# A change to a kernel

A Trainium2 kernel in raw Bass. Each change is traced through the code before it is run; then its result is given, and at the end why.

## The kernel

This version passes the check below. Parts that the changes do not touch are left out, as marked.

~~~python
from contextlib import ExitStack
import concourse.bass as bass
from concourse import mybir
F32 = mybir.dt.float32
F32R = mybir.dt.float32r
BF16 = mybir.dt.bfloat16
I32 = mybir.dt.int32
ALU = mybir.AluOpType
ACT = mybir.ActivationFunctionType
AX_X = mybir.AxisListType.X
P = 128
UNROLL = 4
# ... lines 13 to 15 left out
        self.slot = offset % UNROLL
        self.half = offset % 2
    def times(self, size, add=0):
# ... lines 19 to 24 left out
    def has(self, back):
        return not isinstance(self.loop, int) or self.offset >= back
class Count:
    def __init__(self, sem, per=1):
        self.sem, self.per, self.base = sem, per, 0
    def upto(self, tile, back=0):
        return tile.times(self.per, self.base + self.per * (1 - back))
    def all(self, n):
        return self.base + self.per * n
    def close(self, n):
        self.base += self.per * n
class Slots:
    def __init__(self, sems):
        self.sems, self.bases = sems, [0] * UNROLL
    def sem(self, tile):
        return self.sems[tile.slot]
# ... lines 41 to 44 left out
    def close(self, n):
        self.bases = [v for _, v in self.used(n)]
def in_steps(eng, n, stages):
    deepest = max(lag for lag, _ in stages)
    first = -(-(deepest + UNROLL) // UNROLL)
    last = n // UNROLL
    def straight(steps):
        for s in steps:
            for lag, stage in stages:
                if 0 <= s - lag < n:
                    stage(Tile(0, s - lag))
    if last - first < 2:
        straight(range(n + deepest))
        return
    straight(range(first * UNROLL))
    with eng.Fori(first, last) as i:
        for j in range(UNROLL):
            for lag, stage in stages:
                stage(Tile(i, j - lag))
    straight(range(last * UNROLL, n + deepest))
def build(nc, x, src, dst, edge_weight, w_self0, b_self0, w_neigh0, b_neigh0, gamma, beta,
          w_self1, b_self1, w_neigh1, b_neigh1, w_neigh2, w_qkv, out):
    N, D = x.shape
    E = src.shape[0]
    DC = D // P
    NT = -(-N // P)
    NREST = N - (NT - 1) * P
    ET = -(-E // P)
    EP = ET * P
    ER = E // ET
    HEADS = 8
    FH = D // HEADS
    PAD_NODE = NT * P - 1
    NOWHERE = 4 * EP
    EPS = 1e-5
    BIG = 3.0e38
    assert ER * ET == E and ER <= P and PAD_NODE >= N and D == DC * P and NT <= P and NT * P < 32768
# ... lines 82 to 88 stand in the diff
        def sb(name, shape, dt, where=ctx):
            return where.enter_context(nc.sbuf_tensor(name, shape, dt))
        def pb(name, shape, dt, where):
            return where.enter_context(nc.psum_tensor(name, shape, dt))
        def sem(name):
            return ctx.enter_context(nc.semaphore(name))
# ... lines 95 to 102 left out
        node_idx = sb("node_idx", [P, NT], I32)
# ... lines 104 to 107 left out
        pool_steps = sem("pool_steps")
# ... lines 109 to 112 left out
        def weight_split_steps(where, jobs):
# ... lines 114 to 116 left out
            def load(sp):
                for k, (w, _) in enumerate(jobs):
                    sp.dma_start(stage[:, k], w.rearrange("(c p) n -> p c n", p=P)).then_inc(weight_landed, 16)
            def high(act):
                act.wait_ge(weight_landed, 16 * (base + len(jobs)))
                for k, (_, slot) in enumerate(jobs):
                    nc.scalar.activation(w_hi[slot][:], stage[:, k], ACT.Copy).then_inc(weight_hi_done, 1)
            def low(dve):
# ... lines 125 to 129 left out
        with ExitStack() as ph:
# ... lines 131 to 161 left out
            junk = sb("junk_prep", [P, 3, P], F32, ph)
# ... lines 163 to 172 left out
            p_misc = pb("p_misc", [P, 512], F32, ph)
# ... lines 174 to 198 left out
            rows_in = sem("rows_in")
# ... lines 200 to 204 left out
            def _(sp):
# ... lines 206 to 209 left out
                sp.dma_start(src_all_i[:], src.partition_broadcast(P)).then_inc(edges_in, 16)
# ... lines 211 to 225 left out
                sp.dma_start(same_run[:], same_run_row[0, :].partition_broadcast(P)).then_inc(rows_in, 16)
                sp.wait_ge(rows_in, 16)
            @block.gpsimd
            def _(pool):
                nc.gpsimd.iota(iota_i[:], [[1, P]], base=0, channel_multiplier=0).then_inc(iotas, 1)
                nc.gpsimd.iota(iota_part_i[:], [[0, 1]], base=0, channel_multiplier=1).then_inc(iotas, 1)
                def pick(t):
# ... lines 233 to 240 left out
                    pool.sem_inc(pool_steps, 1)
# ... lines 242 to 246 left out
            def _(act):
# ... lines 248 to 255 left out
            def _(dve):
# ... lines 257 to 290 left out
                def add_hist(t):
# ... lines 292 to 294 left out
                    nc.vector.tensor_tensor(hist[:, bass.ds(t.times(P, P), P)], p_hist[t.half][:],
                                            hist[:, bass.ds(t.times(P), P)], ALU.add).then_inc(hist_sum.sem, 1)
                in_steps(dve, ET, [(0, one_hot), (2, add_hist)])
                total = hist[:, ET * P:(ET + 1) * P]
                dve.wait_ge(hist_sum.sem, hist_sum.all(ET))
# ... lines 300 to 311 left out
                def make_table(t):
                    if t.has(2):
                        dve.wait_ge(looked.sem, looked.upto(t, 2))
                    nc.vector.tensor_tensor(table[:, t.half, 0:P], base[:], hist[:, bass.ds(t.times(P), P)],
                                            ALU.add).then_inc(table_done.sem, 1)
                def rank(t):
# ... lines 318 to 321 left out
                    nc.vector.scalar_tensor_tensor(junk[:, 0, :], same.rearrange("p q o -> p (q o)"), rec[:, column, 0],
                                                   earlier[:], ALU.is_equal, ALU.mult, accum_out=rank_b[:, column])
                    at = bass.ds(t.times(P), P)
                    dve.wait_ge(looked.sem, looked.upto(t))
                    nc.vector.scalar_tensor_tensor(junk[:, 1, :], p_look[t.half][:, 0:P], 1.0, hot_lo[:, at],
                                                   ALU.mult, ALU.mult, accum_out=rank_a[:, column])
                    nc.vector.scalar_tensor_tensor(junk[:, 2, :], p_look[t.half][:, P:2 * P], 1.0, hot_lo[:, at],
                                                   ALU.mult, ALU.mult, accum_out=rec[:, column, 3])\
                        .then_inc(ranked.sem, 1)
                in_steps(dve, ET, [(0, make_table), (2, rank)])
                dve.wait_ge(ranked.sem, ranked.all(ET))
# ... lines 333 to 339 stand in the diff
                    .then_inc(rows_ready, 1)
                nc.vector.tensor_copy(src_t[:], back[:, 1:P + 1, 0]).then_inc(rows_ready, 1)
                for f in range(3):
                    last = nc.vector.tensor_copy(col_t[:, f, :], back[:, 1:P + 1, f + 1])
                last.then_inc(rows_ready, 1)
                dve.wait_ge(cols_mm, 1)
                nc.vector.tensor_copy(src_at[:], p_misc[:, 256:256 + ET])
                nc.vector.tensor_scalar(src_idx[:], p_misc[:, 256:256 + ET], float(N - 1), None, ALU.min)
                nc.vector.tensor_copy(dst_idx[:], p_misc[:, 256 + ET:256 + 2 * ET])
                nc.vector.tensor_copy(weight_at[:], p_misc[:, 256 + 2 * ET:256 + 3 * ET])
                link(nc.vector.tensor_scalar(invdeg_at[:], p_misc[:, 256 + 3 * ET:256 + 4 * ET], 1.0, None, ALU.max))
                nc.vector.reciprocal(invdeg_at[:], invdeg_at[:]).then_inc(cols_ready, 1)
            @block.tensor
            def _(pe):
# ... lines 354 to 380 left out
                nc.tensor.transpose(p_misc[:, 128:256], last_pos[:], ident[:]).then_inc(nodes_mm, 1)
# ... lines 382 to 386 left out
        gathered = slots("gathered")
        gathered2 = slots("gathered2")
        index_picked = Count(sem("index_picked"))
        scaled = Count(sem("scaled"))
        turned = Count(sem("turned"))
        summed = Count(sem("summed"))
        high_done = Count(sem("high_done"))
        low_done = Count(sem("low_done"))
        product_done = Count(sem("product_done"))
        rows_done = Count(sem("rows_done"))
# ... lines 397 to 402 stand in the diff
        y_done = Count(sem("y_done"))
        x_plus_beta = Count(sem("x_plus_beta"))
        scaled_gamma = Count(sem("scaled_gamma"))
        y2_done = Count(sem("y2_done"))
        class Norm:
            def __init__(self, name):
                self.mean = Count(sem(f"{name}_mean"))
                self.squares = Count(sem(f"{name}_squares"))
                self.std = Count(sem(f"{name}_std"))
                self.rstd = Count(sem(f"{name}_rstd"))
                self.scale = Count(sem(f"{name}_scale"))
                self.applied = Count(sem(f"{name}_applied"))
            def close(self, n):
                for count in (self.mean, self.squares, self.std, self.rstd, self.scale, self.applied):
                    count.close(n)
        norm_inner = Norm("inner")
        norm_outer = Norm("outer")
        SUM, NEG_MEAN, SQUARES, STD, RSTD, SHIFT = range(6)
        def norm_steps(norm, y, y_ready, stats, junk, target, target_free):
            def mean(dve, t):
                dve.wait_ge(y_ready.sem, y_ready.upto(t))
                nc.vector.tensor_scalar(stats[:, t.slot, NEG_MEAN:NEG_MEAN + 1], stats[:, t.slot, SUM:SUM + 1],
                                        -1.0 / D, None, ALU.mult).then_inc(norm.mean.sem, 1)
            def squares(act, t):
                act.wait_ge(norm.mean.sem, norm.mean.upto(t))
                nc.scalar.activation(junk[:, t.half, :], y[:, t.slot, :], ACT.Square,
                                     bias=stats[:, t.slot, NEG_MEAN:NEG_MEAN + 1],
                                     accum_out=stats[:, t.slot, SQUARES:SQUARES + 1]).then_inc(norm.squares.sem, 1)
            def std(act, t):
                act.wait_ge(norm.squares.sem, norm.squares.upto(t))
                nc.scalar.activation(stats[:, t.slot, STD:STD + 1], stats[:, t.slot, SQUARES:SQUARES + 1], ACT.Sqrt,
                                     bias=eps[:, 0:1], scale=1.0 / D).then_inc(norm.std.sem, 1)
            def scale(dve, t):
                dve.wait_ge(norm.std.sem, norm.std.upto(t))
                nc.vector.reciprocal(stats[:, t.slot, RSTD:RSTD + 1], stats[:, t.slot, STD:STD + 1])\
                    .then_inc(norm.rstd.sem, 1)
                dve.wait_ge(norm.rstd.sem, norm.rstd.upto(t))
                nc.vector.tensor_tensor(stats[:, t.slot, SHIFT:SHIFT + 1], stats[:, t.slot, NEG_MEAN:NEG_MEAN + 1],
                                        stats[:, t.slot, RSTD:RSTD + 1], ALU.mult).then_inc(norm.scale.sem, 1)
            def apply(act, t):
                act.wait_ge(norm.scale.sem, norm.scale.upto(t))
                target_free(act, t)
                nc.scalar.activation(target(t), y[:, t.slot, :], ACT.Identity,
                                     bias=stats[:, t.slot, SHIFT:SHIFT + 1],
                                     scale=stats[:, t.slot, RSTD:RSTD + 1]).then_inc(norm.applied.sem, 1)
            return mean, squares, std, scale, apply
        def pick_index(pool, cur, indices, t):
            nc.gpsimd.tensor_copy(cur[:, t.slot:t.slot + 1], indices[:, bass.ds(t.times(1), 1)])\
                .then_inc(index_picked.sem, 1)
            pool.wait_ge(index_picked.sem, index_picked.upto(t))
            pool.sem_inc(pool_steps, 1)
        def split_product(bank, hi, lo, slot, w_cols=slice(None)):
            for c in range(DC):
                for a, w in ((hi, w_hi), (hi, w_lo), (lo, w_hi)):
                    last = nc.tensor.matmul(bank, a[:, c, :], w[slot][:, c, w_cols],
# ... lines 458 to 460 left out
        def edge_phase(layer, x_dram, slot, biases, jobs):
            by_weight, by_degree = layer == 2, layer == 0
            with ExitStack() as ph:
                e = sb(f"e{layer}", [P, UNROLL, D], F32, ph)
                cur = sb(f"cur_e{layer}", [P, UNROLL], I32, ph)
                hi = sb(f"edge_hi{layer}", [P, 2, DC, P], F32R, ph)
                lo = sb(f"edge_lo{layer}", [P, 2, DC, P], F32R, ph)
                rows = sb(f"rows{layer}", [P, UNROLL, D], F32, ph)
                bias_in = sb(f"bias_in_e{layer}", [P, 2, D], F32, ph)
                bias = sb(f"bias_e{layer}", [P, D], F32, ph)
                turned_bank = [pb(f"pt_e{layer}{k}", [P, DC, P], F32, ph) for k in range(2)]
                sums = sb(f"sums{layer}", [P, 2, DC, P], F32, ph)
                product_bank = [pb(f"pp_e{layer}{k}", [P, D], F32, ph) for k in range(2)]
                w_load, w_high, w_low = weight_split_steps(ph, jobs)
                block = ph.enter_context(nc.Block())
                @block.sync
                def _(sp):
# ... lines 478 to 483 stand in the diff
                            .then_inc(rows_stored.sem(t), 16)
# ... lines 485 to 490 stand in the diff
                        if t.has(UNROLL):
                            pool.wait_ge(turned.sem, turned.upto(t, UNROLL))
                        pick_index(pool, cur, dst_idx, t)
                        nc.gpsimd.indirect_dma_start(
                            e[:, t.slot, :], None, x_dram,
                            bass.IndirectOffsetOnAxis(ap=cur[:, t.slot:t.slot + 1], axis=0))\
                            .then_inc(gathered.sem(t), 16)
                    in_steps(pool, ET, [(0, gather)])
                @block.scalar
                def _(act):
                    w_high(act)
                    def weigh(t):
                        act.wait_ge(gathered.sem(t), gathered.landed(t))
                        nc.scalar.activation(e[:, t.slot, :], e[:, t.slot, :], ACT.Copy,
                                             scale=weight_at[:, bass.ds(t.times(1), 1)]).then_inc(scaled.sem, 1)
                    def high(t):
                        act.wait_ge(summed.sem, summed.upto(t))
                        if t.has(2):
                            act.wait_ge(product_done.sem, product_done.upto(t, 2))
                        nc.scalar.activation(hi[:, t.half], sums[:, t.half], ACT.Copy).then_inc(high_done.sem, 1)
                    def rows_out_plain(t):
                        act.wait_ge(product_done.sem, product_done.upto(t))
# ... lines 513 to 521 left out
                def _(dve):
                    if biases:
                        dve.wait_ge(consts_in.sem, consts_in.all(len(biases)))
                        nc.vector.tensor_tensor(bias[:], bias_in[:, 0, :], bias_in[:, 1, :], ALU.add)\
                            .then_inc(consts_made.sem, 1)
                    w_low(dve)
                    def run_sums(t):
                        dve.wait_ge(turned.sem, turned.upto(t))
                        if t.has(2):
                            dve.wait_ge(high_done.sem, high_done.upto(t, 2))
                            dve.wait_ge(low_done.sem, low_done.upto(t, 2))
# ... lines 533 to 540 left out
                    def low(t):
                        dve.wait_ge(high_done.sem, high_done.upto(t))
                        if t.has(2):
                            dve.wait_ge(product_done.sem, product_done.upto(t, 2))
                        nc.vector.tensor_tensor(lo[:, t.half], sums[:, t.half], hi[:, t.half].bitcast(F32),
                                                ALU.subtract).then_inc(low_done.sem, 1)
                    def rows_out_bias(t):
                        dve.wait_ge(product_done.sem, product_done.upto(t))
                        if t.has(UNROLL):
                            dve.wait_ge(rows_stored.sem(t), rows_stored.landed(t, 1))
                        if not t.has(1):
                            dve.wait_ge(consts_made.sem, consts_made.all(1))
                        factor = invdeg_at[:, bass.ds(t.times(1), 1)] if by_degree else 1.0
                        nc.vector.scalar_tensor_tensor(rows[:, t.slot, :], product_bank[t.half][:], factor, bias[:],
                                                       ALU.mult, ALU.add).then_inc(rows_done.sem, 1)
                    in_steps(dve, ET, [(0, run_sums), (1, low)] + ([] if by_weight else [(3, rows_out_bias)]))
                @block.tensor
                def _(pe):
                    def turn(t):
                        if by_weight:
                            pe.wait_ge(scaled.sem, scaled.upto(t))
                        else:
                            pe.wait_ge(gathered.sem(t), gathered.landed(t))
# ... lines 564 to 568 left out
                        last.then_inc(turned.sem, 1)
                    def product(t):
                        pe.wait_ge(low_done.sem, low_done.upto(t))
                        if t.has(2):
                            pe.wait_ge(rows_done.sem, rows_done.upto(t, 2))
                        split_product(product_bank[t.half][:], hi[:, t.half], lo[:, t.half], slot)\
                            .then_inc(product_done.sem, 1)
                    in_steps(pe, ET, [(0, turn), (2, product)])
            for count in (index_picked, turned, summed, high_done, low_done, product_done, rows_done):
                count.close(ET)
            for ring in (gathered, rows_stored):
                ring.close(ET)
            if by_weight:
                scaled.close(ET)
# ... lines 583 to 589 stand in the diff
                g = sb(f"g{layer}", [P, UNROLL, D], F32, ph)
                cur = sb(f"cur_n{layer}", [P, UNROLL], I32, ph)
                hi = sb(f"x_hi{layer}", [P, 2, DC, P], F32R, ph)
                lo = sb(f"x_lo{layer}", [P, 2, DC, P], F32R, ph)
                y = sb(f"y{layer}", [P, UNROLL, D], F32, ph)
# ... lines 595 to 632 stand in the diff
                            if inner:
                                sp.wait_ge(x_plus_beta.sem, x_plus_beta.upto(t, UNROLL))
                        n = NREST if isinstance(t.loop, int) and t.offset == NT - 1 else P
                        sp.dma_start(xs[0:n, t.slot, :], x_dram[bass.ds(t.times(P), n), :])\
# ... lines 637 to 649 stand in the diff
                def _(pool):
# ... lines 651 to 671 stand in the diff
                def _(act):
                    w_high(act)
                    def high(t):
                        act.wait_ge(turned.sem, turned.upto(t))
                        if t.has(2):
# ... lines 677 to 696 stand in the diff
                        if t.has(2):
                            dve.wait_ge(product_done.sem, product_done.upto(t, 2))
                        nc.vector.tensor_tensor(lo[:, t.half], turned_bank[t.half][:], hi[:, t.half].bitcast(F32),
                                                ALU.subtract).then_inc(low_done.sem, 1)
                    def residual(t):
                        dve.wait_ge(product_done.sem, product_done.upto(t))
                        dve.wait_ge(gathered.sem(t), gathered.landed(t))
                        nc.vector.tensor_tensor(product_bank[t.half][:], product_bank[t.half][:], g[:, t.slot, :],
# ... lines 705 to 728 stand in the diff
                    def turn(t):
                        pe.wait_ge(x_landed.sem(t), x_landed.landed(t))
                        if t.has(2):
                            pe.wait_ge(low_done.sem, low_done.upto(t, 2))
                        for c in range(DC):
                            last = nc.tensor.transpose(turned_bank[t.half][:, c, :], xs[:, t.slot, c * P:(c + 1) * P],
                                                       ident[:])
                        last.then_inc(turned.sem, 1)
                    def product(t):
                        pe.wait_ge(low_done.sem, low_done.upto(t))
                        if t.has(2):
                            pe.wait_ge(y_done.sem, y_done.upto(t, 2))
# ... lines 741 to 755 stand in the diff
            with ExitStack() as ph:
                xs = sb(f"x{layer}", [P, UNROLL, D], F32, ph)
                g = sb(f"g{layer}", [P, UNROLL, D], F32, ph)
                cur = sb(f"cur_n{layer}", [P, UNROLL], I32, ph)
                y = sb(f"y{layer}", [P, UNROLL, D], F32, ph)
                done = sb(f"done{layer}", [P, UNROLL, D], F32, ph)
                junk = sb(f"junk_n{layer}", [P, 2, D], F32, ph)
                stats = sb(f"stats{layer}", [P, UNROLL, 6], F32, ph)
                w_load, w_high, w_low = weight_split_steps(ph, jobs) if jobs else (None, None, None)
                def done_free(act, t):
                    if t.has(UNROLL):
                        act.wait_ge(rows_stored.sem(t), rows_stored.landed(t, 1))
                mean, squares, std, scale, apply = norm_steps(
                    norm_outer, y, y_done, stats, junk, lambda t: done[:, t.slot, :], done_free)
                block = ph.enter_context(nc.Block())
                @block.sync
                def _(sp):
                    def load(t):
                        n = NREST if isinstance(t.loop, int) and t.offset == NT - 1 else P
                        if t.has(UNROLL):
                            sp.wait_ge(y_done.sem, y_done.upto(t, UNROLL))
                        sp.dma_start(xs[0:n, t.slot, :], x_dram[bass.ds(t.times(P), n), :])\
                            .then_inc(x_landed.sem(t), 16)
                    def store(t):
                        n = NREST if isinstance(t.loop, int) and t.offset == NT - 1 else P
                        sp.wait_ge(norm_outer.applied.sem, norm_outer.applied.upto(t))
# ... lines 782 to 789 left out
                def _(pool):
                    def fetch(t):
                        if t.has(UNROLL):
                            pool.wait_ge(y_done.sem, y_done.upto(t, UNROLL))
                            pool.sem_inc(pool_steps, 1)
                        nc.gpsimd.memset(g[:, t.slot, :], 0.0).then_inc(filled.sem, 1)
                        pool.wait_ge(filled.sem, filled.upto(t))
                        pick_index(pool, cur, node_idx, t)
                        nc.gpsimd.indirect_dma_start(
                            g[:, t.slot, :], None, neigh_rows,
                            bass.IndirectOffsetOnAxis(ap=cur[:, t.slot:t.slot + 1], axis=0),
                            bounds_check=EP - 1, oob_is_err=False).then_inc(gathered.sem(t), 16)
                    in_steps(pool, NT, [(0, fetch)])
                @block.scalar
                def _(act):
                    if jobs:
                        w_high(act)
                    in_steps(act, NT, [(1, lambda t: squares(act, t)), (1, lambda t: std(act, t)),
                                       (3, lambda t: apply(act, t))])
                @block.vector
                def _(dve):
                    def residual(t):
                        dve.wait_ge(x_landed.sem(t), x_landed.landed(t))
                        dve.wait_ge(gathered.sem(t), gathered.landed(t))
                        if t.has(UNROLL):
                            dve.wait_ge(norm_outer.applied.sem, norm_outer.applied.upto(t, UNROLL))
                        nc.vector.scalar_tensor_tensor(
                            y[:, t.slot, :], xs[:, t.slot, :], 1.0, g[:, t.slot, :], ALU.mult, ALU.add,
                            accum_out=stats[:, t.slot, SUM:SUM + 1]).then_inc(y_done.sem, 1)
                    if jobs:
                        w_low(dve)
                    in_steps(dve, NT, [(0, residual), (0, lambda t: mean(dve, t)), (2, lambda t: scale(dve, t))])
            for count in (index_picked, filled, y_done):
                count.close(NT)
            for ring in (gathered, rows_stored, x_landed):
                ring.close(NT)
            norm_outer.close(NT)
        def attention(x_dram):
            with ExitStack() as keep:
                v_all = sb("v_all", [P, ET * D], F32, keep)
                scores = sb("scores", [P, ET * HEADS], F32, keep)
                exps = sb("exps", [P, ET * HEADS], F32, keep)
                query_product(x_dram, v_all, scores)
                softmax_terms(scores, exps)
                weighted_sums(v_all, exps)
        def query_product(x_dram, v_all, scores):
            with ExitStack() as ph:
                e = [sb(f"e_{side}", [P, UNROLL, D], F32, ph) for side in ("src", "dst")]
                cur = [sb(f"cur_{side}", [P, UNROLL], I32, ph) for side in ("src", "dst")]
# ... lines 839 to 854 left out
                def _(pool):
                    def gather(t):
                        if t.has(UNROLL):
                            pool.wait_ge(turned.sem, turned.upto(t, UNROLL))
                        for side in range(2):
                            nc.gpsimd.tensor_copy(cur[side][:, t.slot:t.slot + 1],
                                                  indices[side][:, bass.ds(t.times(1), 1)]).then_inc(picked.sem, 1)
                        pool.wait_ge(picked.sem, picked.upto(t))
                        pool.sem_inc(pool_steps, 1)
# ... lines 864 to 870 left out
                def _(act):
                    def high(t):
                        act.wait_ge(turned.sem, turned.upto(t))
                        if t.has(2):
                            act.wait_ge(product_done.sem, product_done.upto(t, 2))
                        for side in range(2):
                            last = nc.scalar.activation(hi[side][:, t.half], turned_bank[side][:], ACT.Copy)
                        last.then_inc(high_done.sem, 1)
                    def copy_q(t):
# ... lines 880 to 882 left out
                        nc.scalar.activation(q[:, t.half, :], banks["q"][t.half][:], ACT.Copy,
                                             scale=float(FH) ** -0.5).then_inc(q_copied.sem, 1)
                    def copy_v(t):
                        act.wait_ge(product_done.sem, product_done.upto(t))
# ... lines 887 to 890 left out
                def _(dve):
                    def low(t):
                        dve.wait_ge(high_done.sem, high_done.upto(t))
                        if t.has(2):
                            dve.wait_ge(product_done.sem, product_done.upto(t, 2))
# ... lines 896 to 898 left out
                        last.then_inc(low_done.sem, 1)
                    def score(t):
                        dve.wait_ge(product_done.sem, product_done.upto(t))
# ... lines 902 to 907 left out
                        nc.vector.tensor_reduce(scores[:, bass.ds(t.times(HEADS), HEADS)],
                                                qk[:, t.half, :].rearrange("p (h f) -> p h f", h=HEADS),
                                                AX_X, ALU.add).then_inc(scored.sem, 1)
                    in_steps(dve, ET, [(0, low), (2, score)])
                @block.tensor
                def _(pe):
                    def turn(t):
                        for side in range(2):
                            pe.wait_ge(landed[side].sem(t), landed[side].landed(t))
                        if t.has(1):
                            pe.wait_ge(low_done.sem, low_done.upto(t, 1))
# ... lines 919 to 922 left out
                        last.then_inc(turned.sem, 1)
                    def product(t):
                        pe.wait_ge(low_done.sem, low_done.upto(t))
# ... lines 926 to 932 left out
                        split_product(banks["v"][t.half][:], hi[1][:, t.half], lo[1][:, t.half], V_SLOT)\
                            .then_inc(product_done.sem, 1)
# ... lines 935 to 939 left out
        def softmax_terms(scores, exps):
            with ExitStack() as ph:
# ... lines 942 to 958 left out
                def _(pe):
# ... lines 960 to 973 left out
                def _(act):
# ... lines 975 to 981 left out
                def _(dve):
# ... lines 983 to 990 left out
                    nc.vector.tensor_tensor_scan(most[:, ::-1], penalty[:, EP:0:-1], most[:, ::-1], 0.0,
                                                 ALU.add, ALU.max).then_inc(most_steps, 1)
# ... lines 993 to 996 left out
        def weighted_sums(v_all, exps):
            with ExitStack() as ph:
# ... lines 999 to 1018 left out
                def _(sp):
                    sp.dma_start(sorted_src[:], sorted_src_row[0, :].partition_broadcast(P)).then_inc(src_row_in, 16)
                    def store(t):
# ... lines 1022 to 1028 left out
                def _(dve):
                    nc.vector.tensor_copy(only_last[:], ident[:, P - 1:P])
                    dve.wait_ge(src_row_in, 16)
                    def match(t):
# ... lines 1033 to 1038 left out
                        nc.vector.tensor_scalar(carry[:, t.half, :], mine, sorted_src[:, bass.ds(t.times(P), 1)],
                                                ident[:, P - 1:P], ALU.is_equal, ALU.mult).then_inc(matched.sem, 1)
                    def weigh(t):
                        terms = exps[:, bass.ds(t.times(HEADS), HEADS)].unsqueeze(2).to_broadcast([P, HEADS, FH])
                        nc.vector.tensor_tensor(ev[:, t.half, :].rearrange("p (h f) -> p h f", h=HEADS),
                                                v_all[:, bass.ds(t.times(D), D)].rearrange("p (h f) -> p h f", h=HEADS),
                                                terms, ALU.mult).then_inc(weighed.sem, 1)
                    def divide(t):
# ... lines 1047 to 1052 left out
                        nc.vector.reciprocal(den[:, t.half, :], den[:, t.half, :]).then_inc(den_done.sem, 1)
# ... lines 1054 to 1062 left out
                def _(pe):
# ... lines 1064 to 1075 left out
                    def carried(t):
                        if not t.has(1):
                            pe.sem_inc(totals_done.sem, 1)
# ... lines 1079 to 1086 left out
                def _(act):
# ... lines 1088 to 1090 left out
                        if t.has(2):
                            act.wait_ge(den_kept.sem, den_kept.upto(t, 2))
                        nc.scalar.activation(sums[:, t.half, 0:D], sum_bank[t.half][:], ACT.Copy)\
                            .then_inc(totals_copied.sem, 1)
                        nc.scalar.activation(sums[:, t.half, D:D + HEADS], den_bank[t.half][:], ACT.Copy)\
                            .then_inc(totals_copied.sem, 1)
                    in_steps(act, ET, [(0, copy_sums)])
# ... lines 1098 to 1107 stand in the diff
        residual_phase(3, values[2], out, [])
_INS = ["x", "src", "dst", "edge_weight", "L0_gnn_W_self", "L0_gnn_b_self", "L0_gnn_W_neigh", "L0_gnn_b_neigh",
        "L0_gnn_ln_gamma", "L0_gnn_ln_beta", "L1_gnn_self_w", "L1_gnn_self_b", "L1_gnn_neigh_w", "L1_gnn_neigh_b",
        "L2_gnn_weight", "L3_gnn_W"]
_TURNED = {"L0_gnn_W_self", "L0_gnn_W_neigh", "L1_gnn_self_w", "L1_gnn_neigh_w", "L2_gnn_weight"}
def kernel(**inputs):
# ... lines 1114 to 1128 left out
~~~

## The check

Each version is built for the chip and then run in the instruction-level simulator with its race detector on. The run must end, and the outputs must be finite and agree with the reference within bounds. A version can fail by a data race, a semaphore race, a deadlock, NaN or inf, wrong values, a read of memory that it has not written, or a refusal by the build. The simulator fills memory that was never written with NaN and refuses most reads of bytes that still belong to an earlier tile.

## Change 1, to the kernel above

~~~diff
--- before.py
+++ after.py
@@ -82,7 +82,7 @@
     records = nc.dram_tensor("records", [EP + 1, 4], F32, kind="Internal").ap()
     same_run_row = nc.dram_tensor("same_run_row", [1, EP], BF16, kind="Internal").ap()
     sorted_src_row = nc.dram_tensor("sorted_src_row", [1, EP + 1], F32, kind="Internal").ap()
-    neigh_rows = nc.dram_tensor("neigh_rows", [EP, D], F32, kind="Internal").ap()
+    neigh_rows = nc.dram_tensor("neigh_rows", [EP + 1, D], F32, kind="Internal").ap()
     values = [nc.dram_tensor(f"values{i}", [N, D], F32, kind="Internal").ap() for i in range(3)]
     ctx = ExitStack()
     with ctx:
@@ -333,7 +333,7 @@
                 nc.vector.scalar_tensor_tensor(rank_i[:], rank_a[:], 1.0, rank_b[:], ALU.add, ALU.add)\
                     .then_inc(ranks_ready, 1)
                 dve.wait_ge(nodes_mm, 1)
-                nc.vector.tensor_copy(node_idx[:], p_misc[:, 128:128 + NT])
+                nc.vector.tensor_scalar(node_idx[:], p_misc[:, 128:128 + NT], float(EP), None, ALU.min)
                 w_low(dve)
                 dve.wait_ge(back_in, 16 * (ET // 8))
                 nc.vector.tensor_tensor(same_t[:], back[:, 1:P + 1, 0], back[:, 0:P, 0], ALU.is_equal)\
@@ -397,6 +397,7 @@
         rows_stored = slots("rows_stored")
         consts_in = Count(sem("consts_in"), 16)
         consts_made = Count(sem("consts_made"))
+        fill_stored = Count(sem("fill_stored"), 16)
         x_landed = slots("x_landed")
         filled = Count(sem("filled"))
         preact_done = Count(sem("preact_done"))
@@ -478,6 +479,10 @@
                     for k, b in enumerate(biases):
                         sp.dma_start(bias_in[:, k, :], b.partition_broadcast(P)).then_inc(consts_in.sem, 16)
                     w_load(sp)
+                    if biases:
+                        sp.wait_ge(consts_made.sem, consts_made.all(1))
+                        fill = bias_in[0:1, 0, :] if by_degree else bias[0:1, :]
+                        sp.dma_start(neigh_rows[EP:EP + 1, :], fill).then_inc(fill_stored.sem, 16)
                     def store(t):
                         sp.wait_ge(rows_done.sem, rows_done.upto(t))
                         sp.dma_start(neigh_rows[bass.ds(t.times(P), P), :], rows[:, t.slot, :])\
@@ -485,6 +490,8 @@
                     in_steps(sp, ET, [(0, store)])
                     for s, v in rows_stored.used(ET):
                         sp.wait_ge(s, v)
+                    if biases:
+                        sp.wait_ge(fill_stored.sem, fill_stored.all(1))
                 @block.gpsimd
                 def _(pool):
                     def gather(t):
@@ -583,7 +590,8 @@
             if biases:
                 consts_in.close(len(biases))
                 consts_made.close(1)
-        def node_phase(layer, x_dram, y_dram, slot, biases, jobs):
+                fill_stored.close(1)
+        def node_phase(layer, x_dram, y_dram, slot, jobs):
             inner = layer == 0
             with ExitStack() as ph:
                 xs = sb(f"x{layer}", [P, UNROLL, D], F32, ph)
@@ -595,38 +603,31 @@
                 done = sb(f"done{layer}", [P, UNROLL, D], F32, ph)
                 junk = sb(f"junk_n{layer}", [P, 2, D], F32, ph)
                 stats = sb(f"stats{layer}", [P, UNROLL, 6], F32, ph)
-                bias_in = sb(f"bias_in_n{layer}", [P, 4, D], F32, ph)
-                bias = sb(f"bias_n{layer}", [P, D], F32, ph)
+                gamma_beta = sb(f"gamma_beta{layer}", [P, 2, D], F32, ph)
                 turned_bank = [pb(f"pt_n{layer}{k}", [P, DC, P], F32, ph) for k in range(2)]
                 product_bank = [pb(f"pp_n{layer}{k}", [P, D], F32, ph) for k in range(2)]
                 if inner:
                     xb = sb("xb", [P, UNROLL, D], F32, ph)
                     y2 = sb("y_outer", [P, UNROLL, D], F32, ph)
                     stats2 = sb("stats_outer", [P, UNROLL, 6], F32, ph)
-                    z_bank = [pb(f"pz{k}", [P, D], F32, ph) for k in range(2)]
+                    centered = sb("centered", [P, 2, D], F32, ph)
                 w_load, w_high, w_low = weight_split_steps(ph, jobs)
-                rows_in = [*biases, gamma, beta] if inner else list(biases)
+                rows_in = [gamma, beta] if inner else []
                 def done_free(act, t):
                     if t.has(UNROLL):
                         act.wait_ge(rows_stored.sem(t), rows_stored.landed(t, 1))
-                def z_free(act, t):
-                    if t.has(2):
-                        act.wait_ge(y2_done.sem, y2_done.upto(t, 2))
                 if inner:
-                    mean, squares, std, scale, apply = norm_steps(
-                        norm_inner, y, y_done, stats, junk, lambda t: z_bank[t.half][:], z_free)
+                    mean, squares, std, _, _ = norm_steps(norm_inner, y, y_done, stats, junk, None, None)
                     mean2, squares2, std2, scale2, apply2 = norm_steps(
                         norm_outer, y2, y2_done, stats2, junk, lambda t: done[:, t.slot, :], done_free)
-                    used_y, final = norm_inner, norm_outer
                 else:
                     mean, squares, std, scale, apply = norm_steps(
                         norm_outer, y, y_done, stats, junk, lambda t: done[:, t.slot, :], done_free)
-                    used_y = final = norm_outer
                 block = ph.enter_context(nc.Block())
                 @block.sync
                 def _(sp):
                     for k, b in enumerate(rows_in):
-                        sp.dma_start(bias_in[:, k, :], b.partition_broadcast(P)).then_inc(consts_in.sem, 16)
+                        sp.dma_start(gamma_beta[:, k, :], b.partition_broadcast(P)).then_inc(consts_in.sem, 16)
                     def load(t):
                         if t.has(UNROLL):
                             sp.wait_ge(y_done.sem, y_done.upto(t, UNROLL))
@@ -637,13 +638,13 @@
                             .then_inc(x_landed.sem(t), 16)
                     def store(t):
                         n = NREST if isinstance(t.loop, int) and t.offset == NT - 1 else P
-                        sp.wait_ge(final.applied.sem, final.applied.upto(t))
+                        sp.wait_ge(norm_outer.applied.sem, norm_outer.applied.upto(t))
                         sp.dma_start(y_dram[bass.ds(t.times(P), n), :], done[0:n, t.slot, :])\
                             .then_inc(rows_stored.sem(t), 16)
                     def weights(t):
                         if isinstance(t.loop, int) and t.offset == 0:
                             w_load(sp)
-                    in_steps(sp, NT, [(0, load), (3, weights), (11 if inner else 7, store)])
+                    in_steps(sp, NT, [(0, load), (3, weights), (10 if inner else 7, store)])
                     for s, v in rows_stored.used(NT):
                         sp.wait_ge(s, v)
                 @block.gpsimd
@@ -651,21 +652,16 @@
                     def fetch(t):
                         if t.has(UNROLL):
                             pool.wait_ge(preact_done.sem, preact_done.upto(t, UNROLL))
-                            pool.sem_inc(pool_steps, 1)
-                        else:
-                            pool.wait_ge(consts_made.sem, consts_made.all(1))
-                        nc.gpsimd.tensor_copy(g[:, t.slot, :], bias[:]).then_inc(filled.sem, 1)
-                        pool.wait_ge(filled.sem, filled.upto(t))
                         pick_index(pool, cur, node_idx, t)
                         nc.gpsimd.indirect_dma_start(
                             g[:, t.slot, :], None, neigh_rows,
-                            bass.IndirectOffsetOnAxis(ap=cur[:, t.slot:t.slot + 1], axis=0),
-                            bounds_check=EP - 1, oob_is_err=False).then_inc(gathered.sem(t), 16)
+                            bass.IndirectOffsetOnAxis(ap=cur[:, t.slot:t.slot + 1], axis=0))\
+                            .then_inc(gathered.sem(t), 16)
                     def add_beta(t):
                         pool.wait_ge(x_landed.sem(t), x_landed.landed(t))
                         if t.has(UNROLL):
                             pool.wait_ge(y2_done.sem, y2_done.upto(t, UNROLL))
-                        nc.gpsimd.tensor_tensor(xb[:, t.slot, :], xs[:, t.slot, :], bias_in[:, 2, :], ALU.add)\
+                        nc.gpsimd.tensor_tensor(xb[:, t.slot, :], xs[:, t.slot, :], gamma_beta[:, 1, :], ALU.add)\
                             .then_inc(x_plus_beta.sem, 1)
                     in_steps(pool, NT, [(0, fetch)] + ([(2, add_beta)] if inner else []))
                 @block.scalar
@@ -677,20 +673,17 @@
                             act.wait_ge(product_done.sem, product_done.upto(t, 2))
                         nc.scalar.activation(hi[:, t.half], turned_bank[t.half][:], ACT.Copy)\
                             .then_inc(high_done.sem, 1)
-                    stages = [(0, high), (3, lambda t: squares(act, t)), (3, lambda t: std(act, t)),
-                              (5, lambda t: apply(act, t))]
+                    stages = [(0, high), (3, lambda t: squares(act, t)), (3, lambda t: std(act, t))]
                     if inner:
-                        stages += [(7, lambda t: squares2(act, t)), (7, lambda t: std2(act, t)),
-                                   (9, lambda t: apply2(act, t))]
+                        stages += [(6, lambda t: squares2(act, t)), (6, lambda t: std2(act, t)),
+                                   (8, lambda t: apply2(act, t))]
+                    else:
+                        stages += [(5, lambda t: apply(act, t))]
                     in_steps(act, NT, stages)
                 @block.vector
                 def _(dve):
-                    dve.wait_ge(consts_in.sem, consts_in.all(len(rows_in)))
-                    if len(biases) == 2:
-                        nc.vector.tensor_tensor(bias[:], bias_in[:, 0, :], bias_in[:, 1, :], ALU.add)\
-                            .then_inc(consts_made.sem, 1)
-                    else:
-                        nc.vector.tensor_copy(bias[:], bias_in[:, 0, :]).then_inc(consts_made.sem, 1)
+                    if inner:
+                        dve.wait_ge(consts_in.sem, consts_in.all(len(rows_in)))
                     w_low(dve)
                     def low(t):
                         dve.wait_ge(high_done.sem, high_done.upto(t))
@@ -705,24 +698,40 @@
                                                 ALU.add).then_inc(preact_done.sem, 1)
                         dve.wait_ge(preact_done.sem, preact_done.upto(t))
                         if t.has(UNROLL):
-                            dve.wait_ge(used_y.applied.sem, used_y.applied.upto(t, UNROLL))
+                            if inner:
+                                dve.wait_ge(norm_inner.squares.sem, norm_inner.squares.upto(t, UNROLL))
+                                dve.wait_ge(scaled_gamma.sem, scaled_gamma.upto(t, UNROLL))
+                            else:
+                                dve.wait_ge(norm_outer.applied.sem, norm_outer.applied.upto(t, UNROLL))
                         nc.vector.scalar_tensor_tensor(
                             y[:, t.slot, :], product_bank[t.half][:], 0.0, xs[:, t.slot, :], ALU.max, ALU.add,
                             accum_out=stats[:, t.slot, SUM:SUM + 1]).then_inc(y_done.sem, 1)
+                    def center(t):
+                        dve.wait_ge(norm_inner.mean.sem, norm_inner.mean.upto(t))
+                        if t.has(2):
+                            dve.wait_ge(y2_done.sem, y2_done.upto(t, 2))
+                        nc.vector.scalar_tensor_tensor(centered[:, t.half, :], y[:, t.slot, :],
+                                                       stats[:, t.slot, NEG_MEAN:NEG_MEAN + 1], gamma_beta[:, 0, :],
+                                                       ALU.add, ALU.mult).then_inc(scaled_gamma.sem, 1)
                     def outer(t):
-                        dve.wait_ge(norm_inner.applied.sem, norm_inner.applied.upto(t))
-                        nc.vector.tensor_tensor(z_bank[t.half][:], z_bank[t.half][:], bias_in[:, 1, :], ALU.mult)\
-                            .then_inc(scaled_gamma.sem, 1)
+                        dve.wait_ge(norm_inner.std.sem, norm_inner.std.upto(t))
+                        nc.vector.reciprocal(stats[:, t.slot, RSTD:RSTD + 1], stats[:, t.slot, STD:STD + 1])\
+                            .then_inc(norm_inner.rstd.sem, 1)
+                        dve.wait_ge(norm_inner.rstd.sem, norm_inner.rstd.upto(t))
                         dve.wait_ge(scaled_gamma.sem, scaled_gamma.upto(t))
                         dve.wait_ge(x_plus_beta.sem, x_plus_beta.upto(t))
                         if t.has(UNROLL):
                             dve.wait_ge(norm_outer.applied.sem, norm_outer.applied.upto(t, UNROLL))
                         nc.vector.scalar_tensor_tensor(
-                            y2[:, t.slot, :], z_bank[t.half][:], 1.0, xb[:, t.slot, :], ALU.mult, ALU.add,
+                            y2[:, t.slot, :], centered[:, t.half, :], stats[:, t.slot, RSTD:RSTD + 1],
+                            xb[:, t.slot, :], ALU.mult, ALU.add,
                             accum_out=stats2[:, t.slot, SUM:SUM + 1]).then_inc(y2_done.sem, 1)
-                    stages = [(0, low), (2, residual), (2, lambda t: mean(dve, t)), (4, lambda t: scale(dve, t))]
+                    stages = [(0, low), (2, residual), (2, lambda t: mean(dve, t))]
                     if inner:
-                        stages += [(6, outer), (6, lambda t: mean2(dve, t)), (8, lambda t: scale2(dve, t))]
+                        stages += [(3, center), (5, outer), (5, lambda t: mean2(dve, t)),
+                                   (7, lambda t: scale2(dve, t))]
+                    else:
+                        stages += [(4, lambda t: scale(dve, t))]
                     in_steps(dve, NT, stages)
                 @block.tensor
                 def _(pe):
@@ -741,15 +750,15 @@
                         split_product(product_bank[t.half][:], hi[:, t.half], lo[:, t.half], slot)\
                             .then_inc(product_done.sem, 1)
                     in_steps(pe, NT, [(0, turn), (1, product)])
-            for count in (index_picked, filled, turned, high_done, low_done, product_done, preact_done, y_done):
+            for count in (index_picked, turned, high_done, low_done, product_done, preact_done, y_done):
                 count.close(NT)
             for ring in (gathered, rows_stored, x_landed):
                 ring.close(NT)
             consts_in.close(len(rows_in))
-            consts_made.close(1)
             norm_outer.close(NT)
             if inner:
-                norm_inner.close(NT)
+                for count in (norm_inner.mean, norm_inner.squares, norm_inner.std, norm_inner.rstd):
+                    count.close(NT)
                 for count in (x_plus_beta, scaled_gamma, y2_done):
                     count.close(NT)
         def residual_phase(layer, x_dram, y_dram, jobs):
@@ -1098,10 +1107,10 @@
             rows_done.close(ET)
             rows_stored.close(ET)
         edge_phase(0, x, 0, (b_self0, b_neigh0), [(w_neigh1, 2)])
-        node_phase(0, x, values[0], 1, (b_self0,), [(w_self1, 0)])
+        node_phase(0, x, values[0], 1, [(w_self1, 0)])
         edge_phase(1, values[0], 2, (b_self1, b_neigh1), [(w_neigh2, 1)])
         Q_SLOT, K_SLOT, V_SLOT = 2, 0, 1
-        node_phase(1, values[0], values[1], 0, (b_self1, b_neigh1), [(w_qkv[:, 0:D], Q_SLOT)])
+        node_phase(1, values[0], values[1], 0, [(w_qkv[:, 0:D], Q_SLOT)])
         edge_phase(2, values[1], 1, (), [(w_qkv[:, D:2 * D], K_SLOT)])
         residual_phase(2, values[1], values[2], [(w_qkv[:, 2 * D:3 * D], V_SLOT)])
         attention(values[2])
~~~

### Trace

1. Hunks in order.
- `neigh_rows` grows to EP + 1 rows.
- `node_idx` becomes a min with EP.
- A new semaphore `fill_stored` is added.
- The edge phase stores a bias row at row EP and waits for it.
- `node_phase` loses `biases`. `bias_in`/`bias` become `gamma_beta` [P, 2, D].
- `z_bank` (PSUM) is replaced by `centered` [P, 2, D] in SBUF.
- The store lag goes from 11 to 10.
- Pool `fetch` loses its fill, its `filled` wait and its `consts_made` wait. `add_beta` reads `gamma_beta[:, 1, :]`.
- Scalar drops the inner `apply`, and the outer stages move to lags 6 and 8.
- Vector gains `center` (lag 3), and `outer` moves to lag 5.
- The closes and the callers are adjusted.

2. Is the fill row right and ordered? Sync waits `consts_made.all(1)`. Vector increments it after waiting `consts_in.all(len(biases))`, so both `bias_in` and `bias` are ready. The Vector add stands ahead of `w_low(dve)`, and `w_load(sp)` is issued before the new wait, so no cycle forms there. Layer 0 stores `b_self0`, the value the old fill copied. Layer 1 stores `bias`, the old sum of two biases. `sp.wait_ge(fill_stored.sem, fill_stored.all(1))` precedes the end of the block: 16 in layer 0, then 32 after `close(1)`. That matches.

3. Can an index leave the table? After min with EP the largest index is EP, the last row of EP + 1. `residual_phase` keeps `bounds_check=EP - 1`, so EP is still skipped over zeros. The lines that make `last_pos` are left out; nothing printed shows a negative value.

4. Space. In units of D floats per partition, the inner phase goes from 4 + 1 to 2 + 2, one fewer, and frees two PSUM tensors. No growth.

5. Counters. `filled` is now used only in `residual_phase`, which closes it. `consts_made` is incremented only in the edge phase and closed there. `consts_in.close(0)` for layer 1 is neutral. `norm_inner.scale` and `.applied` are never incremented and are left out of the close. These are consistent.

6. Waits lost on Pool. The old first `fetch` waited `consts_made.all(1)`, which followed Vector's `consts_in` wait and so covered the gamma and beta loads. Now `add_beta(0)` at step 2 waits only `x_landed.sem(t)` and then reads `gamma_beta[:, 1, :]`. Does the x load imply that the beta load landed? Both are issued by Sync, beta first, but the Trainium skill's DMA page says completion is not FIFO per issuing engine and that only the full semaphore count shows all data landed. `fetch(4)` at step 4 waits `preact_done`, which does follow Vector's wait, so `add_beta(2)` onward is covered. `add_beta(0)` and `add_beta(1)` are not. This is a genuine missing order between the beta load and two Pool reads.

7. Slot reuse in `fetch`. At t=4, `preact_done.upto(4, 4)` = 1 means `residual(0)` has read `g` slot 0 after its gather landed, so `g` and `cur` slot 0 are free. `pick_index` keeps its own wait and its `pool_steps` increment. Closed.

8. Vector's inner order. The list is `(0, low), (2, residual), (2, mean), (3, center), (5, outer), (5, mean2), (7, scale2)`. `in_steps` runs, for each step s, every stage in list order with tile s − lag.
- Step 3: low(3), residual(1), mean(1), center(0).
- Step 4: low(4), residual(2), mean(2), center(1).
- Step 5: low(5), residual(3), mean(3), center(2), outer(0), and so on.

9. Does `center(2)` find its wait met? It waits `norm_inner.mean.upto(2)` = 3, met by mean(2) at step 4. `t.has(2)` is true for offset 2, so it then runs `dve.wait_ge(y2_done.sem, y2_done.upto(t, 2))`. The value is 2 × 1 + 0 + (1 − 2) = 1. The only increment of `y2_done` is the last instruction of `outer`, and its first is in `outer(0)`. `outer(0)` is step 5 − 5 = 0, the same step, but after `center(2)` in the list. Both sit on Vector's one in-order instruction stream.

10. Could another engine supply that 1? `y2_done` is waited on by Scalar-independent code: Pool's `add_beta` and Vector's `mean2`. None of them increments it. Its base is 0 in layer 0, the only inner layer, and nothing printed increments it earlier. The old `z_free` wait on the same quantity stood on Scalar, where Vector could run ahead; moved onto Vector at lag 3 against lag 5 it waits for itself.

11. Does the loop form alter this? `straight` covers steps 0 to first × UNROLL − 1. The deepest Vector lag is 7, so `first` = ceil(11 / 4) = 3 and steps 0 to 11 are straight; with few tiles all steps are straight. Step 5 is reached either way whenever NT is at least 3. The value of N is not printed, but the ring depths of four and the loop machinery suggest many tiles.

12. Remaining places. `residual(4)` waits `norm_inner.squares` and `scaled_gamma` 1, both met by tile 0. `outer` reads RSTD after `norm_inner.rstd`, `centered` after `scaled_gamma`, and `xb` after `x_plus_beta`. The scalar pointer operands in `center` and `outer` are [P, 1] slices in SBUF, legal for Vector. The store at lag 10 follows `apply2` at lag 8.

13. Weighing. Two faults stand: the unordered beta read in `add_beta(0)` and `add_beta(1)`, and Vector's self-wait in `center(2)`. The self-wait stops the kernel on every schedule, since no increment can ever reach it. The beta read happens earlier in time, but harm there depends on when the load lands, or on the detector not crediting the shared Sync queue. The forecast is a hang in layer 0's node phase, with a reported data race as the main alternative.

Verdict before the run: it deadlocks (chance of passing: 2 in 100).

### Result

The version deadlocked.

~~~text
DeadlockException: Deadlock detected!
simulate(): machine quiescent with 12 timeline(s) still parked — deadlock:
  Core 0: DVE waits for an instruction of its own.
  The program has branches, so an instruction said to be still to come may never run.
  Core 0: DVE is stuck at I-2377 (TensorScalarPtr, kernel.py:713): y2_done (Sem167) is 0 and must be >= 1. DVE I-2383 (TensorScalarPtr, kernel.py:725) would add 1, but comes 3 instructions after this wait, on the same engine; 18 more instructions would add to it.
  Core 0: PL is stuck at I-1877 (TensorTensor, kernel.py:664): y2_done (Sem167) is 0 and must be >= 1. DVE I-2383 (TensorScalarPtr, kernel.py:725) would add 1, but comes 3 instructions after I-2377, where DVE is stuck; 18 more instructions would add to it.
  Core 0: SP is stuck at I-1655 (EventSemaphore, just before kernel.py:637): y_done (Sem164) is 4 and must
~~~

## Trying a fix

Step 9 found it: DVE at kernel.py:713 is `center(2)`, needing `y2_done` 1 from `outer(0)` at kernel.py:725, three instructions later. PL, in `add_beta(4)`, waits behind it; the SP line is cut. Reordering keeps two halves. Step 6's unordered beta read is mended too.

~~~diff
--- before.py
+++ after.py
@@ -664,4 +664,6 @@
                         nc.gpsimd.tensor_tensor(xb[:, t.slot, :], xs[:, t.slot, :], gamma_beta[:, 1, :], ALU.add)\
                             .then_inc(x_plus_beta.sem, 1)
+                    if inner:
+                        pool.wait_ge(consts_in.sem, consts_in.all(len(rows_in)))
                     in_steps(pool, NT, [(0, fetch)] + ([(2, add_beta)] if inner else []))
                 @block.scalar
@@ -729,5 +731,5 @@
                     stages = [(0, low), (2, residual), (2, lambda t: mean(dve, t))]
                     if inner:
-                        stages += [(3, center), (5, outer), (5, lambda t: mean2(dve, t)),
+                        stages += [(5, outer), (3, center), (5, lambda t: mean2(dve, t)),
                                    (7, lambda t: scale2(dve, t))]
                     else:
~~~

At step 5 `outer(0)` now increments `y2_done` before `center(2)` waits, and each later `center` follows the `outer` two tiles back. `center(0)` still precedes `outer(0)` by two steps. Pool waits for both gamma and beta loads, which Sync issues first, so no cycle forms. No space or count changes. The remaining risk is a fault later in the phase or in the new fill row, hidden until now by the hang. Chance of passing: 88 in 100.

The patched version passed the check.

The pass confirms that moving `outer` ahead of `center` ends the self-wait; the patched version was not run on a chip. It cures that fault and keeps the change. "Step 6's unordered beta read" is likely false: `x_landed` likely orders the read already. The Pool wait, not tested alone, then likely adds more order than needed: it holds `fetch(0)`, `fetch(1)` and `fetch(2)`, which all come before `add_beta(0)`, until gamma and beta land.

## Why change 1 failed

The rule follows from `in_steps` and in-order issue: a stage that waits for an increment of its own engine must come after the stage that gives it, and within one step the list order decides. Before the change the corresponding wait stood in `z_free` on Scalar, so Vector could still reach `outer`. A chip would hang too: the Trainium skill's PSUM page says VectorE's queue is strict FIFO, so no later instruction could pass the wait.

The trace in hindsight. The forecast of a hang was right. Steps 8 and 9 decided it, and their numbers recount correctly.

Step 6 is likely false in "This is a genuine missing order", and step 13 repeats it in "Two faults stand". The Trainium skill's DMA page says a semaphore increment lands only after every earlier write from that SDMA engine, across its queues. Beta and the first x tile are both issued by Sync, beta first, each over 128 partitions if there is more than one tile. They likely use all 16 engines, so `x_landed` at 16 implies that beta landed. The failing run got past those reads, to what is likely add_beta(4), and the message printed reports no race; that alone settles nothing about the chip. The patched version waits for `consts_in` as well, so its pass does not test the point.

Step 3 rested on left-out lines for negative indices, and step 11 guessed at many tiles.

To carry over. When a buffer-free wait moves onto the engine that also makes the increment, run one step of the stage list by hand: the stage that frees the buffer's earlier tile (here tile t−2) must run in an earlier step than the stage that waits for it, or be listed ahead of it if both fall in the same step.
